# A change to a kernel

A Trainium2 kernel in raw Bass. Each change is traced through the code before it is run; then its result is given, and at the end why.

## The inputs

From the reference program:

~~~python
kernel_name = 'mk_seq_postln_d1_jaxref_r4_b1f5cf'
_drawn_inputs = setup_inputs
def setup_inputs(seed: int=0):
    np.random.seed(seed)
    _w = jnp.asarray
    def _L0_attn_setup():
        import jax, jax.numpy as jnp
        import numpy as np
        B, SQ, HIDDEN = (2, 512, 512)
        HEADS, GROUPS, KVC = (16, 4, 128)
        HPG = HEADS // GROUPS
        LAYER_INDEX = 1
        SCALE = KVC ** (-0.5)
        key = jax.random.key(seed)
        k1, k2, k3, k4 = jax.random.split(key, 4)
        return {'x': jax.random.normal(k1, (B, SQ, HIDDEN), jnp.float32), 'w_q': jax.random.normal(k2, (HIDDEN, HEADS * KVC), jnp.float32) * 0.02, 'w_kv': jax.random.normal(k3, (HIDDEN, 2 * GROUPS * KVC), jnp.float32) * 0.02, 'w_dense': jax.random.normal(k4, (HEADS * KVC, HIDDEN), jnp.float32) * 0.02}
    _L0_attn_in = _L0_attn_setup()
    def _L0_ffn_setup():
        import jax, jax.numpy as jnp
        import numpy as np
        D_MODEL = 512
        D_EXPERT = 2048
        EPS = 1e-08
        def ternary_quant(w):
            scale = jnp.mean(jnp.abs(w)) + EPS
            q = jnp.clip(jnp.round(w / scale), -1.0, 1.0) * scale
            return w + jax.lax.stop_gradient(q - w)
        key = jax.random.key(seed)
        k_x, k_up, k_gate, k_down = jax.random.split(key, 4)
        std_in = 1.0 / np.sqrt(D_MODEL)
        std_exp = 1.0 / np.sqrt(D_EXPERT)
        return {'x': jax.random.normal(k_x, (4, 512, D_MODEL), dtype=jnp.float32), 'W_up': jax.random.normal(k_up, (D_EXPERT, D_MODEL), dtype=jnp.float32) * std_in, 'W_gate': jax.random.normal(k_gate, (D_EXPERT, D_MODEL), dtype=jnp.float32) * std_in, 'W_down': jax.random.normal(k_down, (D_MODEL, D_EXPERT), dtype=jnp.float32) * std_exp}
    _L0_ffn_in = _L0_ffn_setup()
    _d = {'L0_attn_x': _L0_attn_in['x'], 'L0_attn_w_q': _L0_attn_in['w_q'], 'L0_attn_w_kv': _L0_attn_in['w_kv'], 'L0_attn_w_dense': _L0_attn_in['w_dense'], 'L0_ffn_W_up': _L0_ffn_in['W_up'], 'L0_ffn_W_gate': _L0_ffn_in['W_gate'], 'L0_ffn_W_down': _L0_ffn_in['W_down']}
    _x0 = _d['L0_attn_x']
    _d['L0_attn_x'] = jax.random.normal(jax.random.fold_in(jax.random.key(seed), 1), (4, 512, 512), dtype=_x0.dtype)
    del _x0
    return _d
def setup_inputs(seed=0):
    import zlib
    import numpy as np
    out = dict(_drawn_inputs(seed))
    spreads = {}
    factors = {'L0_attn_w_q': 6.013}
    for name, (base, spread) in spreads.items():
        noise = np.random.default_rng([zlib.crc32(name.encode()), seed]).standard_normal(out[name].shape)
        drawn = base * np.exp(spread * noise) if base else spread * noise
        out[name] = jnp.asarray(drawn.astype(out[name].dtype))
    for name, factor in factors.items():
        out[name] = (out[name] * factor).astype(out[name].dtype)
    return out
~~~

## The kernel

This version passes the check below. Parts that the changes do not touch are left out, as marked.

~~~python
from contextlib import ExitStack
import concourse.bass as bass
from concourse import mybir
F32 = mybir.dt.float32
F32R = mybir.dt.float32r
ALU = mybir.AluOpType
ACT = mybir.ActivationFunctionType
P = 128
B = 4
S = 512
D = 512
KT = D // P
G = 4
HPG = 4
DH = 128
E = 2048
C = 4
ET = E // C // P
QT = S // P
N = B * HPG
SCALE = DH ** -0.5
LN_EPS = 1e-5
QUANT_EPS = 1e-8
NEG = -3.0e38
TILE_ORDER = (0, 2, 1, 3)
S_PSUM = {0: 0, 2: 128, 1: 512, 3: 1024}
S_SBUF = {0: 0, 2: 128, 1: 512, 3: 768}
PW = 1280
PT_AT = {0: 0, 1: 512, 3: 896, 2: 1024}
PT_CHUNKS = (((0,), 0, 512), ((1, 3), 512, 512), ((2,), 1024, 256))
RAW = 5
FRAW = 4
def layer(nc, x, x_t, w_q, w_k, w_v, w_dense, w_up, w_gate, w_down, out):
    with ExitStack() as ctx:
        def sb(name, shape, dt=F32):
            return ctx.enter_context(nc.sbuf_tensor(name, shape, dt))
        def sem(name):
            return ctx.enter_context(nc.semaphore(name))
        xt_hi = sb("xt_hi", [P, KT, B * S], F32R)
        xt_lo = sb("xt_lo", [P, KT, B * S], F32R)
        resid = sb("resid", [P, B * QT, D])
# ... lines 42 to 45 left out
        wk_hi = sb("wk_hi", [P, KT * P], F32R)
        wk_lo = sb("wk_lo", [P, KT * P], F32R)
        wv_hi = sb("wv_hi", [P, KT * P], F32R)
        wv_lo = sb("wv_lo", [P, KT * P], F32R)
        raw = sb("raw", [P, RAW, 512])
        fraw = sb("fraw", [P, FRAW, 512])
# ... lines 52 to 65 left out
        ones = sb("ones", [P, P])
# ... lines 67 to 81 left out
        ps = ctx.enter_context(nc.psum_tensor("ps", [P, 8, 512], F32))
        flat = ps[:, :, :].rearrange("p a b -> p (a b)")
        PT_BANKS, Q_BANK, CTX_BANK, OUT_BANK = (3, 4, 3), 5, 6, 7
        UP_BANK, GATE_BANK, DOWN_BANK, LN_BANK = 0, 2, 6, 4
        sil = probs[:, 0, 0:1024].rearrange("p (a s) -> p a s", a=2)
        hid = probs[:, 1, 0:1024].rearrange("p (a s) -> p a s", a=2)
        x_nat = x.rearrange("b (t p) d -> b p t d", p=P)
        out_nat = out.rearrange("b (t p) d -> b p t d", p=P)
        raw_landed = [sem(f"raw_landed{i}") for i in range(RAW)]
        fraw_landed = [sem(f"fraw_landed{i}") for i in range(FRAW)]
        resid_loaded = sem("resid_loaded")
        zeroed = sem("zeroed")
        consts = sem("consts")
        first_hi = sem("first_hi")
        first_split = sem("first_split")
        x_hi_pool = sem("x_hi_pool")
        x_split_pool = sem("x_split_pool")
        w_hi_done = sem("w_hi_done")
# ... lines 100 to 105 left out
        k_ready = sem("k_ready")
# ... lines 107 to 119 left out
        abs_done = sem("abs_done")
# ... lines 121 to 151 left out
        silu_done = sem("silu_done")
        hid_done = sem("hid_done")
        hid_hi = sem("hid_hi")
        hid_split = sem("hid_split")
        down_added = sem("down_added")
        stored = sem("stored")
        first = ([("x", 0, 0), ("k", 0, 0), ("x", 0, 1), ("q", 0, 0), ("x", 0, 2), ("x", 0, 3), ("v", 0, 0)]
                 + [("q", 0, h) for h in (1, 2, 3)] + [("x", b, k) for b in (1, 2, 3) for k in range(KT)])
        current = [("d", 0, h) for h in range(HPG)]
        ahead = [("k", 1, 0), ("q", 1, 0), ("v", 1, 0), ("q", 1, 1), ("q", 1, 2), ("q", 1, 3)]
        PER_G = len(current) + len(ahead)
        assert PER_G % RAW == 0
        N_FIRST = len(first)
        slot_of = {}
# ... lines 166 to 172 left out
        PER_SLOT = 16 * (PER_G // RAW)
# ... lines 174 to 177 left out
        NW_FIRST = len(on_pool_w)
        def parts(piece):
            kind, i, j = piece
            at = slice(i * S, (i + 1) * S)
            return {"x": lambda: (xt_hi[:, j, at], xt_lo[:, j, at]),
                    "k": lambda: (wk_hi[:], wk_lo[:]), "v": lambda: (wv_hi[:], wv_lo[:]),
                    "q": lambda: (wa_hi[:, j, :], wa_lo[:, j, :]),
                    "d": lambda: (wd_hi[:, j, :], wd_lo[:, j, :])}[kind]()
        def source(piece, g):
            kind, ahead_by, j = piece
            if kind == "x":
                return x_t[ahead_by, j]
            at = g if ahead_by == 0 else nc.s_assert_within(g + 1, 1, G - 1, skip_runtime_bounds_check_because="the branch holds it below the last")
            return {"k": w_k, "v": w_v}[kind][at] if kind in "kv" else {"q": w_q, "d": w_dense}[kind][at, j]
        START = 5
        block = ctx.enter_context(nc.Block())
        @block.sync
        def _(sp):
            def release(piece):
                if piece in on_vector:
                    sp.wait_ge(first_split, on_vector.index(piece) + 1)
                elif piece in on_pool_x:
                    sp.wait_ge(x_split_pool, on_pool_x.index(piece) + 1)
                else:
                    sp.wait_ge(w_split, on_pool_w.index(piece) + 1)
            for m, piece in enumerate(first):
                if m >= RAW:
                    release(first[m - RAW])
                sp.dma_start(raw[:, m % RAW, :], source(piece, 0)).then_inc(raw_landed[m % RAW], 16)
                if m == 12:
                    for b in range(B):
                        sp.dma_start(resid[:, b * QT:(b + 1) * QT, :], x_nat[b]).then_inc(resid_loaded, 16)
            for piece in first[-RAW:]:
                release(piece)
            with sp.Fori(0, G) as g:
                def load(m):
                    piece = (current + ahead)[m]
                    s = slot_of["loop", piece]
                    if m >= RAW:
                        sp.wait_ge(w_split, g * PER_G + NW_FIRST + m - RAW + 1)
                    sp.dma_start(raw[:, s, :], source(piece, g)).then_inc(raw_landed[s], 16)
                def load_ffn(n):
                    which, et = divmod(n, ET)
                    s = n % FRAW
                    if n >= FRAW:
                        sp.wait_ge(abs_done, START + g * 3 * ET + n - FRAW + 1)
                    sp.dma_start(fraw[:, s, :], (w_up, w_gate, w_down)[which][g, et]).then_inc(fraw_landed[s], 16)
                sp.wait_ge(w_split, g * PER_G + NW_FIRST)
                sp.wait_ge(abs_done, START + g * 3 * ET)
                for m in range(4):
                    load(m)
                for n in range(3 * ET):
                    load_ffn(n)
                    with_next = {5: (4,), 6: (5,), 7: (6,), 8: (7,), 9: (8,)}
                    if n in with_next:
                        with sp.If(g < G - 1):
                            for m in with_next[n]:
                                load(m)
                with sp.If(g < G - 1):
                    load(9)
            sp.wait_ge(abs_done, START + G * 3 * ET)
            order0 = [(w, et) for et in range(ET) for w in (0, 1)]
            for m, (w, et) in enumerate(order0):
                if m >= FRAW:
                    sp.wait_ge(tern_done, m - FRAW + 1)
                sp.dma_start(fraw[:, m % FRAW, :], (w_up, w_gate)[w][0, et]).then_inc(fraw_landed[m % FRAW], 16)
            with sp.Fori(0, C) as c:
                for m in range(3 * ET):
                    if m < ET:
                        sp.wait_ge(tern_done, c * 3 * ET + 2 * ET + m - FRAW + 1)
                        sp.dma_start(fraw[:, m % FRAW, :], w_down[c, m]).then_inc(fraw_landed[m % FRAW], 16)
                with sp.If(c < C - 1):
                    for m, (w, et) in enumerate(order0):
                        m += ET
                        sp.wait_ge(tern_done, c * 3 * ET + 2 * ET + m - FRAW + 1)
                        sp.dma_start(fraw[:, m % FRAW, :], (w_up, w_gate)[w][nc.s_assert_within(c + 1, 1, C - 1, skip_runtime_bounds_check_because="the branch holds it below the last"), et]).then_inc(
                            fraw_landed[m % FRAW], 16)
            for b in range(B):
                sp.wait_ge(ln_done, B * QT + (b + 1) * QT)
                sp.dma_start(out_nat[b], resid[:, b * QT:(b + 1) * QT, :]).then_inc(stored, 16)
            sp.wait_ge(stored, 16 * B)
        @block.gpsimd
        def _(pool):
            nc.gpsimd.memset(mask[:], 0.0).then_inc(zeroed, 1)
            nc.gpsimd.memset(ident[:], 0.0).then_inc(zeroed, 1)
            nc.gpsimd.memset(ones[:], 1.0).then_inc(consts, 1)
            nc.gpsimd.memset(power[:], -0.5).then_inc(consts, 1)
            nc.gpsimd.memset(abs_tot[:], 0.0).then_inc(consts, 1)
            pool.wait_ge(zeroed, 2)
            nc.gpsimd.affine_select(out=mask[:, S - P:S], in_=mask[:, S - P:S], compare_op=ALU.is_ge, fill=NEG,
                                    base=0, pattern=[[-1, P]], channel_multiplier=1).then_inc(consts, 1)
            nc.gpsimd.affine_select(out=ident[:], in_=ident[:], compare_op=ALU.not_equal, fill=1.0,
                                    base=0, pattern=[[-1, P]], channel_multiplier=1).then_inc(consts, 1)
            def wait_apart():
                pool.sem_inc(pool_passed, 1)
            pool.sem_inc(wk_split, 1)
            pool.sem_inc(wv_split, 1)
            pool.sem_inc(wq_split, 2)
            def weight(piece, phase, base_landed, n_hi):
                s = slot_of[phase, piece]
                pool.wait_ge(raw_landed[s], base_landed + landed_at[phase, piece])
                hi, lo = parts(piece)
                done = {"k": wk_split, "v": wv_split, "q": wq_split, "d": wd_split}[piece[0]]
                wait_apart()
                nc.gpsimd.tensor_copy(hi, raw[:, s, :]).then_inc(w_hi_done, 1)
                pool.wait_ge(w_hi_done, n_hi)
                nc.gpsimd.tensor_tensor(lo, raw[:, s, :], hi.bitcast(F32), ALU.subtract).then_inc(w_split, 1)
                pool.wait_ge(w_split, n_hi)
                pool.sem_inc(done, 1)
            for m, piece in enumerate(on_pool_w):
                weight(piece, "first", 0, m + 1)
            for m, piece in enumerate(on_pool_x):
                s = slot_of["first", piece]
                pool.wait_ge(raw_landed[s], landed_at["first", piece])
                hi, lo = parts(piece)
                nc.gpsimd.tensor_copy(hi, raw[:, s, :]).then_inc(x_hi_pool, 1)
                pool.wait_ge(x_hi_pool, m + 1)
                nc.gpsimd.tensor_tensor(lo, raw[:, s, :], hi.bitcast(F32), ALU.subtract).then_inc(x_split_pool, 1)
            with pool.Fori(0, G) as g:
                for n in range(N):
                    if n in (2, 3):
                        pool.wait_ge(out_ready, START + g * N)
                        for m in (2 * (n - 2), 2 * (n - 2) + 1):
                            weight(current[m], "loop", g * PER_SLOT, g * PER_G + NW_FIRST + m + 1)
                    when = {12: (0, 1), 13: (2, 3), 14: (4,), 15: (5,)}
                    if n in when:
                        with pool.If(g < G - 1):
                            for m in when[n]:
                                kind, _, j = ahead[m]
                                if kind == "k":
                                    pool.wait_ge(k_ready, g * B + B)
                                elif kind == "v":
                                    pool.wait_ge(vt_ready, g * B + B)
                                else:
                                    pool.wait_ge(q_ready, g * N + N - HPG + j + 1)
                                weight(ahead[m], "loop", g * PER_SLOT, g * PER_G + NW_FIRST + 4 + m + 1)
            def one_over_std(batches):
                pool.wait_ge(stats_done, batches + 1)
                nc.gpsimd.tensor_scalar(std[:], mv[:, :, 1], LN_EPS, None, ALU.add).then_inc(std_done, 1)
                pool.wait_ge(std_done, batches + 1)
                nc.gpsimd.tensor_tensor(rstd[:], std[:], power[:], ALU.pow).then_inc(rstd_done, 1)
            for batches in range(2 * B):
                one_over_std(batches)
        @block.scalar
        def _(act):
# ... lines 323 to 325 left out
            for m, piece in enumerate(on_vector):
                s = slot_of["first", piece]
                act.wait_ge(raw_landed[s], landed_at["first", piece])
                copy(parts(piece)[0], raw[:, s, :]).then_inc(first_hi, 1)
            act.wait_ge(k_ready, 1)
            copy(kt_hi[:], ps[:, OUT_BANK, :]).then_inc(k_hi, 1)
            act.wait_ge(q_ready, 1)
            copy(qt_hi[:], ps[:, Q_BANK, :]).then_inc(q_hi, 1)
            def pt_evacuate(head, chunk):
                _, at, w = PT_CHUNKS[chunk]
                act.wait_ge(pt_ready, START + head * 3 - 2 + chunk)
                copy(pt_hi[:, at:at + w], ps[:, PT_BANKS[chunk], 0:w]).then_inc(pt_hi_done, 1)
            def ctx_evacuate(head, b, h):
                act.wait_ge(ctx_ready, START + head)
                copy(mid_hi[:, b % 2, h, :], ps[:, CTX_BANK, :]).then_inc(ctx_hi, 1)
            def next_q(g, n):
                act.wait_ge(q_ready, g * N + n + 2)
                copy(qt_hi[:], ps[:, Q_BANK, :]).then_inc(q_hi, 1)
            def next_k(g, b):
                act.wait_ge(k_ready, g * B + b + 2)
                copy(kt_hi[:], ps[:, OUT_BANK, :]).then_inc(k_hi, 1)
            with act.Fori(0, G) as g:
                for n in range(N):
                    b, h = divmod(n, HPG)
                    before = (b, h - 1) if h else ((b - 1) % B, HPG - 1)
                    if n:
                        pt_evacuate(g * N + n, 0)
                        pt_evacuate(g * N + n, 1)
                    else:
                        with act.If(g > 0):
                            pt_evacuate(g * N + n, 0)
                            pt_evacuate(g * N + n, 1)
                    act.wait_ge(negmax_done, g * N + n + 1)
                    for i in TILE_ORDER:
                        t = probs[:, n % 2, S_SBUF[i]:S_SBUF[i] + P * (i + 1)]
                        nc.scalar.activation(t, t, ACT.Exp, bias=negmax[:, n % 2, i:i + 1], scale=SCALE,
                                             accum_out=rowsum[:, n % 2, i:i + 1]).then_inc(exp_done, 1)
                    if n < N - 1:
                        next_q(g, n)
                    else:
                        with act.If(g < G - 1):
                            next_q(g, n)
                    if n:
                        pt_evacuate(g * N + n, 2)
                    else:
                        with act.If(g > 0):
                            pt_evacuate(g * N + n, 2)
                    if h == 3:
                        if b < B - 1:
                            next_k(g, b)
                        else:
                            with act.If(g < G - 1):
                                next_k(g, b)
                    if h == 0:
                        act.wait_ge(vt_ready, g * B + b + 1)
                        copy(vt[:], ps[:, OUT_BANK, :]).then_inc(vt_copied, 1)
                    if n:
                        ctx_evacuate(g * N + n, *before)
# ... lines 384 to 386 left out
                    if h == 0:
                        act.wait_ge(v_ready, g * B + b + 1)
                        copy(v_hi[:], ps[:, OUT_BANK, :]).then_inc(v_hi_done, 1)
                    if n < 3 * ET:
                        which, et = divmod(n, ET)
                        s = n % FRAW
                        act.wait_ge(fraw_landed[s], g * 16 * (3 * ET // FRAW) + 16 * (n // FRAW + 1))
                        act.wait_ge(abs_added, START + g)
                        nc.scalar.activation(fraw[:, s, :], fraw[:, s, :], ACT.Abs,
                                             accum_out=abs_part[:, which, et:et + 1]).then_inc(abs_done, 1)
            for chunk in range(3):
                pt_evacuate(G * N, chunk)
            ctx_evacuate(G * N, B - 1, HPG - 1)
            def x1_transposed(b):
                for k in range(KT):
                    act.wait_ge(x1t_ready, b * KT + k + 1)
                    copy(xt_hi[:, k, b * S:(b + 1) * S], ps[:, LN_BANK + k % 2, :]).then_inc(x1t_hi, 1)
            x1_transposed(0)
            with act.Fori(0, C) as c:
                for u in range(N):
                    b, et = divmod(u, ET)
                    act.wait_ge(up_ready, c * N + u + 1)
                    if u >= 2:
                        act.wait_ge(hid_done, START + c * N + u - 1)
                    nc.scalar.activation(sil[:, u % 2, :], ps[:, UP_BANK + u % 2, :], ACT.Silu,
                                         scale=scales[:, 0:1]).then_inc(silu_done, 1)
                    act.wait_ge(hid_done, START + c * N + u + 1)
                    copy(mid_hi[:, b % 2, et, :], hid[:, u % 2, :]).then_inc(hid_hi, 1)
                    if et == 1 and b < B - 1:
                        with act.If(c < 1):
                            x1_transposed(b + 1)
        @block.vector
        def _(dve):
# ... lines 420 to 422 left out
            def link(ins):
                links[0] += 1
                ins.then_inc(step, 1)
                dve.wait_ge(step, links[0])
            def low(lo, src, hi):
                return nc.vector.tensor_tensor(lo, src, hi.bitcast(F32), ALU.subtract)
            for m, piece in enumerate(on_vector):
                hi, lo = parts(piece)
                dve.wait_ge(first_hi, m + 1)
                low(lo, raw[:, slot_of["first", piece], :], hi).then_inc(first_split, 1)
            dve.wait_ge(k_hi, 1)
            low(kt_lo[:], ps[:, OUT_BANK, :], kt_hi[:]).then_inc(k_split, 1)
            dve.wait_ge(q_hi, 1)
            low(qt_lo[:], ps[:, Q_BANK, :], qt_hi[:]).then_inc(q_split, 1)
            dve.wait_ge(consts, 5)
            def pt_low(head, chunk):
                _, at, w = PT_CHUNKS[chunk]
                dve.wait_ge(pt_hi_done, START + head * 3 - 2 + chunk)
                low(pt_lo[:, at:at + w], ps[:, PT_BANKS[chunk], 0:w], pt_hi[:, at:at + w]).then_inc(pt_split, 1)
            def ctx_low(head, b, h):
                dve.wait_ge(ctx_hi, START + head)
                low(mid_lo[:, b % 2, h, :], ps[:, CTX_BANK, :], mid_hi[:, b % 2, h, :]).then_inc(ctx_split, 1)
            def next_q(g, n):
                dve.wait_ge(q_hi, g * N + n + 2)
                low(qt_lo[:], ps[:, Q_BANK, :], qt_hi[:]).then_inc(q_split, 1)
            def next_k(g, b):
                dve.wait_ge(k_hi, g * B + b + 2)
                low(kt_lo[:], ps[:, OUT_BANK, :], kt_hi[:]).then_inc(k_split, 1)
            def add_out(tiles, b, t):
                dve.wait_ge(out_ready, START + tiles)
                dve.wait_ge(resid_loaded, 16 * B)
                r = resid[:, b * QT + t, :]
                nc.vector.tensor_tensor(r, ps[:, OUT_BANK, :], r, ALU.add).then_inc(out_added, 1)
            with dve.Fori(0, G) as g:
                for n in range(N):
# ... lines 458 to 466 left out
                    for a, i in enumerate(TILE_ORDER):
                        w = P * (i + 1)
                        if a != 1:
                            dve.wait_ge(scores_ready, (g * N + n) * 3 + max(a, 1))
                            dve.sem_inc(dve_passed, 1)
                        nc.vector.tensor_tensor_reduce(
                            out=probs[:, n % 2, S_SBUF[i]:S_SBUF[i] + w], in0=flat[:, S_PSUM[i]:S_PSUM[i] + w],
                            in1=mask[:, S - w:S], scale=1.0, scalar=NEG, op0=ALU.add, op1=ALU.max,
                            accum_out=rowmax[:, n % 2, i:i + 1]).then_inc(masked, 1)
                    dve.wait_ge(masked, START + (g * N + n) * 4 + 4)
                    nc.vector.tensor_scalar(negmax[:, n % 2, :], rowmax[:, n % 2, :], -SCALE, None,
                                            ALU.mult).then_inc(negmax_done, 1)
                    tiles = {1: (0, 1), 2: (2, 3)}.get(h)
                    if tiles:
                        if b:
                            add_out(g * N + (b - 1) * QT + tiles[0] + 1, b - 1, tiles[0])
                        else:
                            with dve.If(g > 0):
                                add_out(g * N - QT + tiles[0] + 1, B - 1, tiles[0])
                    if n < N - 1:
                        next_q(g, n)
                    else:
                        with dve.If(g < G - 1):
                            next_q(g, n)
                    if n:
                        pt_low(g * N + n, 2)
                    else:
                        with dve.If(g > 0):
                            pt_low(g * N + n, 2)
                    dve.wait_ge(exp_done, (g * N + n) * 4 + 4)
                    nc.vector.reciprocal(rinv[:, n % 2, :], rowsum[:, n % 2, :]).then_inc(rinv_done, 1)
                    dve.wait_ge(rinv_done, g * N + n + 1)
                    for i in TILE_ORDER:
                        t = probs[:, n % 2, S_SBUF[i]:S_SBUF[i] + P * (i + 1)]
                        nc.vector.tensor_scalar(t, t, rinv[:, n % 2, i:i + 1], None, ALU.mult).then_inc(normed, 1)
                    if tiles:
                        if b:
# ... lines 504 to 518 left out
                    if h == 0:
                        dve.wait_ge(v_hi_done, g * B + b + 1)
                        low(v_lo[:], ps[:, OUT_BANK, :], v_hi[:]).then_inc(v_split, 1)
                dve.wait_ge(abs_done, START + (g + 1) * 3 * ET)
                dve.wait_ge(abs_added, START + g)
                nc.vector.tensor_tensor(abs_tot[:], abs_tot[:], abs_part[:], ALU.add).then_inc(abs_added, 1)
# ... lines 525 to 535 left out
            def take_stats(b, t):
                nc.vector.bn_stats(stats[:, t, :], resid[:, b * QT + t, :]).then_inc(bn_done, 1)
            def layer_norm(b, batches):
                dve.wait_ge(bn_done, (batches + 1) * QT)
                for t in range(QT):
                    nc.vector.bn_aggr(mv[:, t, :], stats[:, t, :]).then_inc(aggr_done, 1)
                dve.wait_ge(aggr_done, (batches + 1) * QT)
                dve.sem_inc(stats_done, 1)
                dve.wait_ge(rstd_done, batches + 1)
                for t in range(QT):
                    r = resid[:, b * QT + t, :]
                    nc.vector.tensor_scalar(r, r, mv[:, t, 0:1], rstd[:, t:t + 1], ALU.subtract,
                                            ALU.mult).then_inc(ln_done, 1)
            def x1_transposed(b):
                for k in range(KT):
                    dve.wait_ge(x1t_hi, b * KT + k + 1)
                    low(xt_lo[:, k, b * S:(b + 1) * S], ps[:, LN_BANK + k % 2, :],
                        xt_hi[:, k, b * S:(b + 1) * S]).then_inc(x1t_split, 1)
            def ternary(which, et, base, m, pieces):
                src = fraw[:, m % FRAW, :]
                dst = (wa_hi, wa_lo, wd_hi)[which][:, et, :]
                dve.wait_ge(fraw_landed[m % FRAW], base + LANDED0 + 16 * (m // FRAW + 1))
                if m:
                    dve.wait_ge(tern_done, pieces)
                nc.vector.tensor_scalar(vt[:], src, nthr[:, which:which + 1], None, ALU.is_lt).then_inc(below_done, 1)
                dve.wait_ge(below_done, pieces + 1)
                nc.vector.scalar_tensor_tensor(dst, src, thr[:, which:which + 1], vt[:], ALU.is_gt,
                                               ALU.subtract).then_inc(tern_done, 1)
# ... lines 564 to 576 left out
            def add_down(tiles, b, t):
                dve.wait_ge(down_ready, START + tiles)
                r = resid[:, b * QT + t, :]
                nc.vector.scalar_tensor_tensor(r, ps[:, DOWN_BANK + t % 2, :], scales[:, 3:4], r,
                                               ALU.mult, ALU.add).then_inc(down_added, 1)
            with dve.Fori(0, C) as c:
                PER_C = 16 * (3 * ET // FRAW)
                for u in range(N):
# ... lines 585 to 589 left out
                    nc.vector.tensor_tensor(hid[:, u % 2, :], ps[:, GATE_BANK + u % 2, :], sil[:, u % 2, :],
                                            ALU.mult).then_inc(hid_done, 1)
                    for t in {1: (0, 1), 2: (2, 3)}.get(et, ()):
                        if b:
# ... lines 594 to 597 left out
                    dve.wait_ge(hid_hi, c * N + u + 1)
                    low(mid_lo[:, b % 2, et, :], hid[:, u % 2, :], mid_hi[:, b % 2, et, :]).then_inc(hid_split, 1)
                    if et == 0 and b < B - 1:
                        with dve.If(c < 1):
# ... lines 602 to 631 left out
        def _(pe):
# ... lines 633 to 635 left out
            def product(bank_ap, terms):
                for n, (w, v) in enumerate(terms):
                    last = mm(bank_ap, w, v, start=n == 0, stop=n == len(terms) - 1)
                return last
            def project(bank, w_hi, w_lo, b):
                at = slice(b * S, (b + 1) * S)
                return product(ps[:, bank, :], [
                    t for k in range(KT) for t in (
                        (w_hi[:, k * P:(k + 1) * P], xt_hi[:, k, at]),
                        (w_hi[:, k * P:(k + 1) * P], xt_lo[:, k, at]),
                        (w_lo[:, k * P:(k + 1) * P], xt_hi[:, k, at]))])
            def x_of(b):
                pe.wait_ge(x_split_pool, b * KT)
            def q_project(b, h):
                project(Q_BANK, wa_hi[:, h, :], wa_lo[:, h, :], b).then_inc(q_ready, 1)
            def k_project(b):
                project(OUT_BANK, wk_hi[:], wk_lo[:], b).then_inc(k_ready, 1)
            def transpose_chunk(par, chunk):
                js, _, _ = PT_CHUNKS[chunk]
                at = 0
                for j in js:
                    for i in range(j, QT):
                        last = nc.tensor.transpose(ps[:, PT_BANKS[chunk], at:at + P],
                                                   probs[:, par, S_SBUF[i] + j * P:S_SBUF[i] + (j + 1) * P], ident[:])
                        at += P
                last.then_inc(pt_ready, 1)
            def transposes_ab(heads, par):
                pe.wait_ge(normed, START + heads * 4 + 4)
                pe.wait_ge(pt_split, START + heads * 3)
                transpose_chunk(par, 0)
                transpose_chunk(par, 1)
            def transposes_c(heads, par):
                pe.wait_ge(pt_split, START + heads * 3 + 1)
                transpose_chunk(par, 2)
            def pv(heads, batches):
# ... lines 671 to 674 left out
                for j in (0, 1, 3, 2):
                    w = S - j * P
                    at = PT_AT[j]
                    for v, p in ((v_hi, pt_hi), (v_hi, pt_lo), (v_lo, pt_hi)):
                        last = mm(ps[:, CTX_BANK, j * P:S], v[:, j * P:(j + 1) * P], p[:, at:at + w],
                                  start=n == 0, stop=n == 3 * QT - 1)
                        n += 1
                last.then_inc(ctx_ready, 1)
            def out_tile(tiles, par, t):
                pe.wait_ge(out_added, START + tiles)
                at = slice(t * P, (t + 1) * P)
                product(ps[:, OUT_BANK, :], [
                    t for h in range(HPG) for t in (
                        (mid_hi[:, par, h, at], wd_hi[:, h, :]),
                        (mid_hi[:, par, h, at], wd_lo[:, h, :]),
                        (mid_lo[:, par, h, at], wd_hi[:, h, :]))]).then_inc(out_ready, 1)
            need = {p: n + 1 for n, p in enumerate(on_vector)}
            pe.wait_ge(first_split, max(need["x", 0, KT - 1], need["k", 0, 0]))
            k_project(0)
            pe.wait_ge(first_split, need["q", 0, 0])
            q_project(0, 0)
            pe.wait_ge(first_split, len(on_vector))
            pe.wait_ge(consts, 5)
            with pe.Fori(0, G) as g:
                for n in range(N):
                    b, h = divmod(n, HPG)
                    if n:
                        transposes_ab(g * N + n - 1, (n - 1) % 2)
# ... lines 703 to 709 left out
                    for i in TILE_ORDER:
                        at, w = slice(i * P, (i + 1) * P), P * (i + 1)
                        last = product(flat[:, S_PSUM[i]:S_PSUM[i] + w], [
                            (qt_hi[:, at], kt_hi[:, 0:w]), (qt_hi[:, at], kt_lo[:, 0:w]), (qt_lo[:, at], kt_hi[:, 0:w])])
                        if i:
                            last.then_inc(scores_ready, 1)
                    tiles = {1: (0, 1), 2: (2, 3)}.get(h)
                    def out_of_batch_before(t, first):
                        if b:
                            if first:
                                pe.wait_ge(ctx_split, START + g * N + b * HPG)
                                pe.wait_ge(v_split, START + g * B + b + 1)
                                if b == 1:
                                    pe.wait_ge(wd_split, (g + 1) * HPG)
                            out_tile(g * N + (b - 1) * QT + t, (b - 1) % 2, t)
                        else:
                            with pe.If(g > 0):
                                if first:
                                    pe.wait_ge(ctx_split, START + g * N)
                                    pe.wait_ge(v_split, START + g * B + b + 1)
                                out_tile(g * N - QT + t, (B - 1) % 2, t)
                    if tiles:
                        out_of_batch_before(tiles[0], h == 1)
                    def next_q():
                        nb, nh = divmod((n + 1) % N, HPG)
                        if nh == 0:
                            x_of(nb)
                        if nb == 0:
                            pe.wait_ge(wq_split, (g + (1 if n == N - 1 else 0)) * HPG + nh + 1)
                        q_project(nb, nh)
                    if n < N - 1:
                        next_q()
                    else:
                        with pe.If(g < G - 1):
                            next_q()
                    if n:
                        transposes_c(g * N + n - 1, (n - 1) % 2)
                    else:
                        with pe.If(g > 0):
                            transposes_c(g * N + n - 1, (n - 1) % 2)
                    if tiles:
                        out_of_batch_before(tiles[1], False)
                    if h == 3:
                        if b < B - 1:
                            pe.wait_ge(out_added, START + g * N + b * QT)
                            k_project(b + 1)
                        else:
                            with pe.If(g < G - 1):
                                pe.wait_ge(out_added, START + g * N + b * QT)
                                pe.wait_ge(wk_split, g + 2)
                                k_project(0)
                    if h == 0:
                        if b == 0:
                            pe.wait_ge(wv_split, g + 1)
                        project(OUT_BANK, wv_hi[:], wv_lo[:], b).then_inc(vt_ready, 1)
                    def pv_before():
                        pv(g * N + n - 1, g * B + (b if h else b - 1) + 1)
# ... lines 767 to 771 left out
                    if h == 0:
                        pe.wait_ge(vt_copied, g * B + b + 1)
                        for t in range(QT):
                            last = nc.tensor.transpose(ps[:, OUT_BANK, t * P:(t + 1) * P], vt[:, t * P:(t + 1) * P], ident[:])
                        last.then_inc(v_ready, 1)
            transposes_ab(G * N - 1, (N - 1) % 2)
            pe.wait_ge(tot_done, 1)
            mm(ps[:, UP_BANK, 0:3], ones[:], abs_sum[:, 0:3], start=True, stop=True).then_inc(tot_ready, 1)
            transposes_c(G * N - 1, (N - 1) % 2)
            pv(G * N - 1, G * B)
            pe.wait_ge(ctx_split, START + G * N)
            def x1_transposed(b):
                pe.wait_ge(ln_done, (b + 1) * QT)
                for k in range(KT):
                    if b * KT + k >= 2:
                        pe.wait_ge(x1t_split, b * KT + k - 1)
                    for t in range(QT):
                        last = nc.tensor.transpose(ps[:, LN_BANK + k % 2, t * P:(t + 1) * P],
                                                   resid[:, b * QT + t, k * P:(k + 1) * P], ident[:])
                    last.then_inc(x1t_ready, 1)
            for t in range(QT):
                out_tile(G * N - QT + t, (B - 1) % 2, t)
                if t == 1:
                    x1_transposed(0)
            def half(bank, w, b):
                at = slice(b * S, (b + 1) * S)
                return product(ps[:, bank, :], [
                    (w[:, k * P:(k + 1) * P], v[:, k, at]) for k in range(KT) for v in (xt_hi, xt_lo)])
            def down_tile(tiles, par, t):
                if t < 2:
                    pe.wait_ge(down_added, START + tiles - t)
                else:
                    pe.wait_ge(down_added, START + tiles - 1)
                at = slice(t * P, (t + 1) * P)
                product(ps[:, DOWN_BANK + t % 2, :], [
                    (v[:, par, et, at], wd_hi[:, et, :]) for et in range(ET) for v in (mid_hi, mid_lo)
                ]).then_inc(down_ready, 1)
            with pe.Fori(0, C) as c:
                for u in range(N):
                    b, et = divmod(u, ET)
                    if et == 0:
                        pe.wait_ge(x1t_split, (b + 1) * KT)
                    if u >= 2:
                        pe.wait_ge(hid_done, START + c * N + u - 1)
                    else:
                        pe.wait_ge(hid_done, START + c * N)
                    if b == 0:
                        pe.wait_ge(tern_done, c * 3 * ET + 2 * et + 2)
                    half(UP_BANK + u % 2, wa_hi[:, et, :], b).then_inc(up_ready, 1)
                    half(GATE_BANK + u % 2, wa_lo[:, et, :], b).then_inc(gate_ready, 1)
                    for t in {1: (0, 1), 2: (2, 3)}.get(et, ()):
                        if b:
# ... lines 824 to 839 left out
def kernel(**inputs):
# ... lines 841 to 845 left out
    def by_column(w, n):
        return np.ascontiguousarray(np.asarray(w).reshape(KT, P, n, P).transpose(2, 1, 0, 3).reshape(n, P, KT * P))
# ... lines 848 to 859 left out
    args = [nc.dram_tensor(f"in_{name}", a.shape, mybir.dt.from_np(a.dtype), kind="ExternalInput").ap()
            for name, a in arrays.items()]
    args.append(nc.dram_tensor("out", (B, S, D), F32, kind="ExternalOutput").ap())
# ... lines 863 to 866 left out
~~~

## The check

Each version is built for the chip and then run in the instruction-level simulator with its race detector on. The run must end, and the outputs must be finite and agree with the reference within bounds. A version can fail by a data race, a semaphore race, a deadlock, NaN or inf, wrong values, a read of memory that it has not written, or a refusal by the build. The simulator fills memory that was never written with NaN and refuses most reads of bytes that still belong to an earlier tile.

## Change 1, to the kernel above

~~~diff
--- before.py
+++ after.py
@@ -155,7 +155,7 @@
         hid_split = sem("hid_split")
         down_added = sem("down_added")
         stored = sem("stored")
-        first = ([("x", 0, 0), ("k", 0, 0), ("x", 0, 1), ("q", 0, 0), ("x", 0, 2), ("x", 0, 3), ("v", 0, 0)]
+        first = ([("k", 0, 0)] + [("x", 0, k) for k in range(KT)] + [("q", 0, 0), ("v", 0, 0)]
                  + [("q", 0, h) for h in (1, 2, 3)] + [("x", b, k) for b in (1, 2, 3) for k in range(KT)])
         current = [("d", 0, h) for h in range(HPG)]
         ahead = [("k", 1, 0), ("q", 1, 0), ("v", 1, 0), ("q", 1, 1), ("q", 1, 2), ("q", 1, 3)]
@@ -183,11 +183,14 @@
                     "k": lambda: (wk_hi[:], wk_lo[:]), "v": lambda: (wv_hi[:], wv_lo[:]),
                     "q": lambda: (wa_hi[:, j, :], wa_lo[:, j, :]),
                     "d": lambda: (wd_hi[:, j, :], wd_lo[:, j, :])}[kind]()
+        def after(i, n):
+            return nc.s_assert_within(i + 1, 1, n - 1,
+                                      skip_runtime_bounds_check_because="under If(i < n - 1)")
         def source(piece, g):
             kind, ahead_by, j = piece
             if kind == "x":
                 return x_t[ahead_by, j]
-            at = g if ahead_by == 0 else nc.s_assert_within(g + 1, 1, G - 1, skip_runtime_bounds_check_because="the branch holds it below the last")
+            at = after(g, G) if ahead_by else g
             return {"k": w_k, "v": w_v}[kind][at] if kind in "kv" else {"q": w_q, "d": w_dense}[kind][at, j]
         START = 5
         block = ctx.enter_context(nc.Block())
@@ -204,9 +207,8 @@
                 if m >= RAW:
                     release(first[m - RAW])
                 sp.dma_start(raw[:, m % RAW, :], source(piece, 0)).then_inc(raw_landed[m % RAW], 16)
-                if m == 12:
-                    for b in range(B):
-                        sp.dma_start(resid[:, b * QT:(b + 1) * QT, :], x_nat[b]).then_inc(resid_loaded, 16)
+            for b in range(B):
+                sp.dma_start(resid[:, b * QT:(b + 1) * QT, :], x_nat[b]).then_inc(resid_loaded, 16)
             for piece in first[-RAW:]:
                 release(piece)
             with sp.Fori(0, G) as g:
@@ -216,25 +218,12 @@
                     if m >= RAW:
                         sp.wait_ge(w_split, g * PER_G + NW_FIRST + m - RAW + 1)
                     sp.dma_start(raw[:, s, :], source(piece, g)).then_inc(raw_landed[s], 16)
-                def load_ffn(n):
-                    which, et = divmod(n, ET)
-                    s = n % FRAW
-                    if n >= FRAW:
-                        sp.wait_ge(abs_done, START + g * 3 * ET + n - FRAW + 1)
-                    sp.dma_start(fraw[:, s, :], (w_up, w_gate, w_down)[which][g, et]).then_inc(fraw_landed[s], 16)
                 sp.wait_ge(w_split, g * PER_G + NW_FIRST)
-                sp.wait_ge(abs_done, START + g * 3 * ET)
-                for m in range(4):
+                for m in range(len(current)):
                     load(m)
-                for n in range(3 * ET):
-                    load_ffn(n)
-                    with_next = {5: (4,), 6: (5,), 7: (6,), 8: (7,), 9: (8,)}
-                    if n in with_next:
-                        with sp.If(g < G - 1):
-                            for m in with_next[n]:
-                                load(m)
                 with sp.If(g < G - 1):
-                    load(9)
+                    for m in range(len(current), PER_G):
+                        load(m)
             sp.wait_ge(abs_done, START + G * 3 * ET)
             order0 = [(w, et) for et in range(ET) for w in (0, 1)]
             for m, (w, et) in enumerate(order0):
@@ -250,7 +239,7 @@
                     for m, (w, et) in enumerate(order0):
                         m += ET
                         sp.wait_ge(tern_done, c * 3 * ET + 2 * ET + m - FRAW + 1)
-                        sp.dma_start(fraw[:, m % FRAW, :], (w_up, w_gate)[w][nc.s_assert_within(c + 1, 1, C - 1, skip_runtime_bounds_check_because="the branch holds it below the last"), et]).then_inc(
+                        sp.dma_start(fraw[:, m % FRAW, :], (w_up, w_gate)[w][after(c, C), et]).then_inc(
                             fraw_landed[m % FRAW], 16)
             for b in range(B):
                 sp.wait_ge(ln_done, B * QT + (b + 1) * QT)
@@ -270,6 +259,8 @@
                                     base=0, pattern=[[-1, P]], channel_multiplier=1).then_inc(consts, 1)
             def wait_apart():
                 pool.sem_inc(pool_passed, 1)
+            def round_to(dst, src):
+                return nc.gpsimd.tensor_tensor(dst, src, src, ALU.max)
             pool.sem_inc(wk_split, 1)
             pool.sem_inc(wv_split, 1)
             pool.sem_inc(wq_split, 2)
@@ -279,7 +270,7 @@
                 hi, lo = parts(piece)
                 done = {"k": wk_split, "v": wv_split, "q": wq_split, "d": wd_split}[piece[0]]
                 wait_apart()
-                nc.gpsimd.tensor_copy(hi, raw[:, s, :]).then_inc(w_hi_done, 1)
+                round_to(hi, raw[:, s, :]).then_inc(w_hi_done, 1)
                 pool.wait_ge(w_hi_done, n_hi)
                 nc.gpsimd.tensor_tensor(lo, raw[:, s, :], hi.bitcast(F32), ALU.subtract).then_inc(w_split, 1)
                 pool.wait_ge(w_split, n_hi)
@@ -290,7 +281,7 @@
                 s = slot_of["first", piece]
                 pool.wait_ge(raw_landed[s], landed_at["first", piece])
                 hi, lo = parts(piece)
-                nc.gpsimd.tensor_copy(hi, raw[:, s, :]).then_inc(x_hi_pool, 1)
+                round_to(hi, raw[:, s, :]).then_inc(x_hi_pool, 1)
                 pool.wait_ge(x_hi_pool, m + 1)
                 nc.gpsimd.tensor_tensor(lo, raw[:, s, :], hi.bitcast(F32), ALU.subtract).then_inc(x_split_pool, 1)
             with pool.Fori(0, G) as g:
@@ -344,6 +335,12 @@
             def next_k(g, b):
                 act.wait_ge(k_ready, g * B + b + 2)
                 copy(kt_hi[:], ps[:, OUT_BANK, :]).then_inc(k_hi, 1)
+            def load_ffn(at, n):
+                which, et = divmod(n, ET)
+                act.dma_start(fraw[:, n % FRAW, :], (w_up, w_gate, w_down)[which][at, et]).then_inc(
+                    fraw_landed[n % FRAW], 16)
+            for n in range(FRAW - 1):
+                load_ffn(0, n)
             with act.Fori(0, G) as g:
                 for n in range(N):
                     b, h = divmod(n, HPG)
@@ -355,6 +352,11 @@
                         with act.If(g > 0):
                             pt_evacuate(g * N + n, 0)
                             pt_evacuate(g * N + n, 1)
+                    if n:
+                        pt_evacuate(g * N + n, 2)
+                    else:
+                        with act.If(g > 0):
+                            pt_evacuate(g * N + n, 2)
                     act.wait_ge(negmax_done, g * N + n + 1)
                     for i in TILE_ORDER:
                         t = probs[:, n % 2, S_SBUF[i]:S_SBUF[i] + P * (i + 1)]
@@ -365,11 +367,6 @@
                     else:
                         with act.If(g < G - 1):
                             next_q(g, n)
-                    if n:
-                        pt_evacuate(g * N + n, 2)
-                    else:
-                        with act.If(g > 0):
-                            pt_evacuate(g * N + n, 2)
                     if h == 3:
                         if b < B - 1:
                             next_k(g, b)
@@ -394,6 +391,13 @@
                         act.wait_ge(abs_added, START + g)
                         nc.scalar.activation(fraw[:, s, :], fraw[:, s, :], ACT.Abs,
                                              accum_out=abs_part[:, which, et:et + 1]).then_inc(abs_done, 1)
+                        if n + FRAW - 1 < 3 * ET:
+                            act.wait_ge(abs_done, START + g * 3 * ET + n)
+                            load_ffn(g, n + FRAW - 1)
+                        else:
+                            with act.If(g < G - 1):
+                                act.wait_ge(abs_done, START + g * 3 * ET + n)
+                                load_ffn(after(g, G), n + FRAW - 1 - 3 * ET)
             for chunk in range(3):
                 pt_evacuate(G * N, chunk)
             ctx_evacuate(G * N, B - 1, HPG - 1)
@@ -476,6 +480,11 @@
                     dve.wait_ge(masked, START + (g * N + n) * 4 + 4)
                     nc.vector.tensor_scalar(negmax[:, n % 2, :], rowmax[:, n % 2, :], -SCALE, None,
                                             ALU.mult).then_inc(negmax_done, 1)
+                    if n:
+                        pt_low(g * N + n, 2)
+                    else:
+                        with dve.If(g > 0):
+                            pt_low(g * N + n, 2)
                     tiles = {1: (0, 1), 2: (2, 3)}.get(h)
                     if tiles:
                         if b:
@@ -488,11 +497,6 @@
                     else:
                         with dve.If(g < G - 1):
                             next_q(g, n)
-                    if n:
-                        pt_low(g * N + n, 2)
-                    else:
-                        with dve.If(g > 0):
-                            pt_low(g * N + n, 2)
                     dve.wait_ge(exp_done, (g * N + n) * 4 + 4)
                     nc.vector.reciprocal(rinv[:, n % 2, :], rowsum[:, n % 2, :]).then_inc(rinv_done, 1)
                     dve.wait_ge(rinv_done, g * N + n + 1)
@@ -689,8 +693,13 @@
                         (mid_hi[:, par, h, at], wd_lo[:, h, :]),
                         (mid_lo[:, par, h, at], wd_hi[:, h, :]))]).then_inc(out_ready, 1)
             need = {p: n + 1 for n, p in enumerate(on_vector)}
-            pe.wait_ge(first_split, max(need["x", 0, KT - 1], need["k", 0, 0]))
-            k_project(0)
+            for k in range(KT):
+                pe.wait_ge(first_split, need["x", 0, k])
+                at = slice(k * P, (k + 1) * P)
+                for n, (w, v) in enumerate(((wk_hi, xt_hi), (wk_hi, xt_lo), (wk_lo, xt_hi))):
+                    last = mm(ps[:, OUT_BANK, :], w[:, at], v[:, k, 0:S], start=k + n == 0,
+                              stop=k == KT - 1 and n == 2)
+            last.then_inc(k_ready, 1)
             pe.wait_ge(first_split, need["q", 0, 0])
             q_project(0, 0)
             pe.wait_ge(first_split, len(on_vector))
@@ -713,6 +722,11 @@
                             (qt_hi[:, at], kt_hi[:, 0:w]), (qt_hi[:, at], kt_lo[:, 0:w]), (qt_lo[:, at], kt_hi[:, 0:w])])
                         if i:
                             last.then_inc(scores_ready, 1)
+                    if n:
+                        transposes_c(g * N + n - 1, (n - 1) % 2)
+                    else:
+                        with pe.If(g > 0):
+                            transposes_c(g * N + n - 1, (n - 1) % 2)
                     tiles = {1: (0, 1), 2: (2, 3)}.get(h)
                     def out_of_batch_before(t, first):
                         if b:
@@ -742,11 +756,6 @@
                     else:
                         with pe.If(g < G - 1):
                             next_q()
-                    if n:
-                        transposes_c(g * N + n - 1, (n - 1) % 2)
-                    else:
-                        with pe.If(g > 0):
-                            transposes_c(g * N + n - 1, (n - 1) % 2)
                     if tiles:
                         out_of_batch_before(tiles[1], False)
                     if h == 3:
~~~

### Trace

1. Hunks in order.
 - `first` is reordered: k, x0..x3, q0, v, q1..q3, then x of batches 1 to 3. It touches `raw` slots and `raw_landed`, and `on_vector` if that list derives from `first`.
 - `after(i, n)` replaces two inline asserted indices.
 - The `resid` DMAs move from m == 12 to after the whole loop over `first`.
 - Sync's G loop loses `load_ffn` and the `abs_done` wait. Loads 4..9 go under one `If`.
 - Pool's `round_to` (`tensor_tensor` max of src with src) replaces `tensor_copy` for `hi`.
 - Scalar gains `load_ffn`: three loads before the loop, then one after each Abs. It touches `fraw`, `fraw_landed`, `abs_done`.
 - Chunk 2 of P transposed moves earlier on scalar (before the `negmax_done` wait), vector (after negmax) and PE (after the scores). It touches bank 3, `pt_hi`, `pt_lo`, `pt_ready`, `pt_hi_done`, `pt_split`.
 - The first `k_project(0)` becomes a per-k loop of waits and matmuls into OUT_BANK.

2. Order of `first`. The old length is 7+3+12 = 22 and the new one is 1+4+2+3+12 = 22, so `N_FIRST` holds. The definitions of `on_vector`, `on_pool_w`, `landed_at` and `slot_of` are left out. The primings `wk_split` 1, `wv_split` 1, `wq_split` 2 match a vector share of x0..x3, k, q0, v, q1, which is the first eight pieces under both orders. Slot reuse: m=5 (q0) waits for the release of k, and m=6 (v) for x0. Releases follow the list order when the shares follow `first`. No piece is waited for before its own DMA.

3. Does the first K projection read `wk` too early? `pe.wait_ge(first_split, need["x", 0, k])` no longer names k. If `on_vector` keeps the order of `first`, k is entry 1 and x0 entry 2. Vector's `low` for k increments first, and scalar's hi copy of k is waited for through `first_hi` before that. A wait for 2 then covers `wk_hi`, `wk_lo`, `xt_hi[:,0]`, `xt_lo[:,0]`; waits for 3, 4 and 5 cover the rest. The move of k to the head of `first` is what makes this hold; the left-out list remains the one unseen dependency. `start` is true only for k=0, n=0 and `stop` only for k=3, n=2, giving 12 products as in `project`. `k_ready` rises once, from the final matmul. OUT_BANK has no other user yet.

4. `resid` later. The consumer `add_out` waits `resid_loaded` for 16*B = 64, the full count of all four DMAs. Could sync stall before issuing them on something that needs `resid`? The releases up to m=21 wait on `first_split`, `w_split` and `x_split_pool`, which need only `raw` landings and elementwise work. No circle.

5. Sync G loop. At trip g it waits `w_split` for g*10+NW_FIRST, then loads 0..3. Load 4 has no wait, but five consecutive loads use five slots, all freed by that wait (and for g=0 by the releases of the last five pieces). Load 5 waits for current[0], ..., load 9 for ahead[0], as before. The last trip loads only 0..3. Removed waits: `abs_done` at the top and inside `load_ffn`; these guarded only `fraw`. Pool converts current at n=2,3 and ahead from n=12; sync blocking for load 9 holds nothing else up now that `fraw` is not its job.

6. `fraw` on scalar: is a slot overwritten while in use? Before the loop, n=0,1,2 fill slots 0,1,2. At g=0, n=0 scalar waits `fraw_landed[0]` >= 16, runs Abs, then waits `abs_done` >= START and loads piece 3 into slot 3, never used before. At n=1 it waits START+1 (piece 0 complete) and loads piece 4 into slot 0. At n=8 it waits START+8 (pieces 0..7) and loads 11 into slot 3, last held by 7. At n=9 under the `If` it waits START+9 and loads piece 0 of g+1 into slot 0, last held by 8. At n=11 it loads piece 2 into slot 2, last held by 10. At g=1, n=0 the wait START+12 covers piece 11, the holder of slot 3. Every overwrite has a completion wait, not mere issue order.

7. Landing counts. Each slot gets 3 loads per g, 48 increments, and the wait is g*48 + 16*(n//4+1). For g=3, n=11 that is 144+48 = 192, the full total. A slot's next DMA issues only after its previous Abs completed, which itself waited for the full count, so two in-flight DMAs never share one semaphore, the hazard the Trainium skill's DMA page describes. Afterwards sync also increments `fraw_landed`. Is that ordered? Sync waits `abs_done` >= START+48 first, which implies every scalar load has landed and been consumed. The totals are unchanged, so the `LANDED0` base used by `ternary` keeps its meaning. The primer of `abs_done` is in left-out lines, but sync formerly waited for START at g=0, so it exists.

8. Scalar DMA legality. `load_ffn(g, …)` uses scalar's own loop register, and `after(g, G)` lies under `If(g < G - 1)`. Scalar issuing a plain copy is HWDGE with no cast. The source shape and slot are the ones sync used.

9. `round_to`. The output is F32R and the inputs F32 in SBUF; the neighbouring `lo` subtraction has the same engine, operand kinds and output type. Max of a value with itself is that value, rounded on the F32R write. The wait on `w_hi_done`/`x_hi_pool` still separates it from the reader of `hi`.

10. Chunk 2 moved: deadlock? At head n, PE runs `transposes_ab(n-1)`, the scores of n, then `transposes_c(n-1)`, which waits `pt_split` START+(n-1)*3+1, that is vector's chunk 0. Scalar evacuates 0, 1, then waits for chunk 2. Vector's chunk 0 and 1 calls are in left-out lines 458 to 466, before the masking by position. Vector then masks scores n, makes negmax and does chunk 2, which needs scalar's evacuation. Scalar's chunk 2 needs PE past the scores, and PE's scores need q and k splits from earlier heads. Scalar's `negmax_done` wait follows its own chunk 2, and vector's negmax precedes its chunk 2: no cycle. For n=0, g=0 all three engines skip under the same condition; for n=0, g>0 all run.

11. Chunk 2 moved: data hazards. Bank 3 holds chunk 0 until vector finishes, which implies scalar finished; PE's wait covers both. The next `transposes_ab(n)` waits `pt_split` START+3n, all three chunks of n-1. `pt_hi[1024:1280]` was last read by `pv(n-2)`, issued on PE in trip n-1, before these transposes; matmuls complete in program order, so `pt_ready` implies that read is over. `pt_lo` is covered through `pt_hi_done`. Scores occupy flat 0..1535, banks 0 to 2, apart from bank 3. `probs` of parity n-1 is read earlier than before, which only loosens its reuse.

12. Remaining places. `next_q`, `add_out` and the out tiles keep their mutual order on each engine; tile 1 still waits for `out_added` of tile 0, which vector reaches after chunk 2, already evacuated by scalar before the exps. `after(c, C)` on sync computes the same index as before.

13. Weighing. No printed line yields a race, a cycle or a wrong count. The riskiest new access is scalar's refill of `fraw`, closed by `act.wait_ge(abs_done, START + g * 3 * ET + n)`. Next is the early read of `wk_hi`/`wk_lo`, which rests on k leading the unseen `on_vector` list. The expectation is a pass.

Verdict before the run: it passes the check (chance of passing: 85 in 100).

### Result

The version was refused by the build.

~~~text
AssertionError: tensor_tensor on nc.gpsimd: max with in0 dt.float32, in1 dt.float32 and out dt.float32r has no Pool-engine datapath: with a floating-point out the Pool engine runs only pow, or add, subtract and mult on floating-point inputs (neuron-cc: NCC_IBIR766 "the Pool engine only supports pow/add/subtract/mult for float TensorTensor", or NCC_IXCG966 / NCC_IXCG083 when in0 is a 32- or 64-bit integer); use nc.vector.tensor_tensor
  line 248, in layer: @block.gpsimd
  line 279, in _: weight(piece, "first", 0, m + 1)
  line 273, in weight: round_to(hi, raw[:, s, :]).then_inc(w_hi_done, 1)
  line 263, in round_to: return nc.gpsimd.tensor_tensor(dst, src, src, ALU.max)
~~~

## Trying a fix

The build refuses `tensor_tensor` on `nc.gpsimd`: `max` with both inputs float32 and an output of float32r has no Pool datapath. For a floating-point output a Pool `tensor_tensor` runs only pow, or add, subtract and mult on floating-point inputs. The traceback goes from `weight(piece, "first", 0, m + 1)` to `round_to(hi, raw[:, s, :])` and ends at `ALU.max`, which the change brought in. The neighbouring `lo` subtraction has the same operand types, but its operation is an allowed one, so it says nothing for `max`. A repair that keeps the rounding on Pool must give it an operation that it has, which leaves `src` unchanged apart from the rounding to float32r. `tensor_copy` did exactly this in the passing kernel. Placed inside `round_to`, it mends both callers, the weights and the x pieces; moving the work to vector would upset that engine's order. No other printed Pool instruction uses `max` on tensors.

~~~diff
--- before.py
+++ after.py
@@ -261,5 +261,5 @@
                 pool.sem_inc(pool_passed, 1)
             def round_to(dst, src):
-                return nc.gpsimd.tensor_tensor(dst, src, src, ALU.max)
+                return nc.gpsimd.tensor_copy(dst, src)
             pool.sem_inc(wk_split, 1)
             pool.sem_inc(wv_split, 1)
~~~

The copy is the instruction that both callers issued in the passing kernel, with the same operands and the same increments, so the refusal goes and no count moves. The remaining risk is a fault that the early refusal hid: the scalar refills of `fraw`, the earlier chunk 2, or the first K projection, which rests on the left-out order of `on_vector`. The printed waits close the first two, and k now likely leads that list. Chance of passing: 87 in 100.

The patched version passed the check.

The run confirms that the copy in `round_to` cures the refusal, for both callers, and that the whole program passes, though it was not run on a chip. It gives up one part of the change: the rounding is again a `tensor_copy`. No run tested another hunk alone. The forecast guessed at `on_vector`, and for chunk 2 its "printed waits" lean also on left-out lines 458 to 466.

## Why change 1 failed

With a floating-point output, the operator of a Pool `tensor_tensor` decides whether the instruction exists, whatever the engine accepts with the same operands and another operator. The rule comes from the message. Before the change the rounding was a `tensor_copy`, and the printed `tensor_tensor` instructions on Pool used `ALU.subtract` or `ALU.pow`, so none met it.

On a chip. The build refuses this version, so no program exists and nothing reaches a chip.

The trace in hindsight. Step 9 went wrong. It took `round_to` as legal because "the neighbouring `lo` subtraction has the same engine, operand kinds and output type". That comparison left out the operator, `ALU.max` against `ALU.subtract`, which was what decided. The step then argued that the value is right, which does not show that the engine can run the instruction.

The printed code gave a warning: max on Pool was a new pairing of operator and engine, with no precedent among the printed instructions of the passing kernel.

The failing version was never built, so its run tested none of the trace's other steps. The patched version ran with the `fraw` refill, the earlier chunk 2 and the new first K projection in place, and passed, which agrees with steps 3, 6, 10 and 11. Step 13 weighed only the new accesses and not the new instruction, so its expectation of a pass was wrong.

To carry over. When a change puts a new ALU operator on a Pool `tensor_tensor` with a floating-point output, check the operator itself against what that engine runs (by the message: pow, or add, subtract and mult on floating-point inputs); a neighbour with the same operands but another operator proves nothing.
